# A change to a kernel

A Trainium2 kernel in raw Bass. Each change is traced through the code before it is run; then its result is given, and at the end why.

## The inputs

From the reference program:

~~~python
kernel_name = 'mk_xattn_ffn_d2_seqx_r8_28faa9'
~~~

The reference program's inputs, by name, type and shape:

~~~text
x: float32 [4, 512, 128]
ctx_1024: float32 [4, 77, 128]
mask_BxSxS2_ik0: int32 [4, 512, 77]
L0_xattn_fm_w: float32 [8, 8]
L0_xattn_fm_b: float32 [8]
L0_xattn_fc_w: float32 [128, 256]
L0_xattn_fc_b: float32 [128]
L0_ffn_gate_W: float32 [128, 8]
L0_ffn_W1: float32 [8, 128, 64]
L0_ffn_b1: float32 [8, 64]
L0_ffn_W2: float32 [8, 64, 128]
L0_ffn_b2: float32 [8, 128]
L0_ffn_Ws1: float32 [128, 64]
L0_ffn_bs1: float32 [64]
L0_ffn_Ws2: float32 [64, 128]
L0_ffn_bs2: float32 [128]
L0_ffn_route_scale: float32 []
L1_xattn_Wq: float32 [128, 128]
L1_xattn_bq: float32 [128]
L1_xattn_Wk: float32 [128, 128]
L1_xattn_bk: float32 [128]
L1_xattn_Wv: float32 [128, 128]
L1_xattn_bv: float32 [128]
L1_xattn_Wo: float32 [128, 128]
L1_xattn_bo: float32 [128]
L1_ffn_gate_w: float32 [8, 128]
L1_ffn_gate_up_w: float32 [8, 1024, 128]
L1_ffn_down_w: float32 [8, 128, 512]
~~~

## The kernel

This version passes the check below. Parts that the changes do not touch are left out, as marked.

~~~python
from contextlib import ExitStack
import concourse.bass as bass
from concourse import mybir
F32 = mybir.dt.float32
F32R = mybir.dt.float32r
BF16 = mybir.dt.bfloat16
I32 = mybir.dt.int32
ALU = mybir.AluOpType
ACT = mybir.ActivationFunctionType
AX = mybir.AxisListType
P = 128
NB, SEQ, D = 4, 512, 128
NI = SEQ // P
KEYS = 77
HEADS, HD, FD = 16, 8, 16
GH = 4
NG = HEADS // GH
GK = GH * KEYS
R = P // GH
E0, H0 = 8, 64
E1, F1 = 8, 512
NT = NB * NI
CH = 2
ROWS = NT * P
NBLK = CH * NT + E1 - 1
EPS = 1e-5
BIG = 3.0e38
SCALE = float(D) ** -0.5
UNUSED = -1.0e4
RING = 4
STEPS = NB * NG
def maxima(G, part):
    if part == 2:
        return [(NB - 1, n) for n in range(NI)] if G == 2 * NG - 1 else []
    if G < 2 * NG:
        b, n = G // NG + 1, NI * (G % NG) + 2 * part
    elif G < 3 * NG - 1:
        b, n = NB - 1, NI * (G % NG + 1) + 2 * part
    else:
        return []
    return [(b, n), (b, n + 1)]
TURN_MAX = {NG - 1: 1, 2 * NG - 1: 2, 3 * NG - 2: 3}
TURN_KEYS = {2: 1, NG: 2, 2 * NG + 1: 3}
TURN_XN = {1: 2, NG + 1: 3}
EARLY = 2
GR = 32
FC_ROW = 3 * E0 + 1
BR = 3 * GR
HOT_DVE = 27
VAL_DVE = 8
XR = 4
UNROLL = 8
PACK = 6
LOOP0 = 4
LOOP1 = LOOP0 + (NBLK - 1 - LOOP0) // UNROLL * UNROLL
def two_layer_kernel(nc, A, out):
    with ExitStack() as ctx:
        def sem(name):
            return ctx.enter_context(nc.semaphore(name))
        def sb(name, shape, dt=F32, at=ctx):
            return at.enter_context(nc.sbuf_tensor(name, shape, dt))
        ps = ctx.enter_context(nc.psum_tensor("ps", [P, 8, 512], F32))
        bank = [ps[:, i, :] for i in range(8)]
# ... lines 64 to 69 left out
        ident = sb("ident", [P, P])
# ... lines 71 to 77 left out
        W2 = pack1[:, E0 * H0 + H0 + E0:E0 * H0 + H0 + E0 + 4 * D].rearrange("p (c d) -> p c d", c=4)
        b1 = pack1[:, E0 * H0 + H0 + E0 + 4 * D:E0 * H0 + H0 + E0 + 4 * D + 4]
        Ws2 = sb("Ws2", [P, D])
# ... lines 81 to 83 left out
        b2s = sb("b2s", [BR, D], BF16)
# ... lines 85 to 110 left out
        l0 = ExitStack()
        qs = sb("qs", [P, NB, NG, SEQ], at=l0)
        qh = sb("qh", [P, 2, NG, SEQ], F32R, at=l0)
        kst = sb("kst", [P, NG, NB * KEYS + P - KEYS], at=l0)
        kb = sb("kb", [P, NB, NG, GK], F32R, at=l0)
        Vx = sb("Vx", [P, NB, NG * P], at=l0)
        ex = sb("ex", [P, RING, 2, SEQ], at=l0)
        oT = sb("oT", [P, 2, SEQ], at=l0)
        ctxT = sb("ctxT", [P, NB * KEYS], at=l0)
        pack0 = sb("pack0", [P, P + 2 + GH], at=l0)
# ... lines 121 to 126 left out
        KT = sb("KT", [P, NB * KEYS], at=l0)
        VT = sb("VT", [P, NB * KEYS], at=l0)
        mx = sb("mx", [P, 2, NI, HEADS], at=l0)
        mT = sb("mT", [HEADS, 2, SEQ], at=l0)
        rec = sb("rec", [P, 2, NI, GH], at=l0)
        on = sb("on", [P, 2, NI, HEADS * FD], at=l0)
        onT = sb("onT", [P, NI, 2, P], at=l0)
        l0.close()
        mlp = ExitStack()
        hraw = sb("hraw", [P, 2, SEQ], at=mlp)
        hg = sb("hg", [P, 2, 4, SEQ], at=mlp)
        hs = sb("hs", [P, 2, SEQ // 2], at=mlp)
        gT3 = sb("gT3", [BR, NB, SEQ], BF16, at=mlp)
        mlp.close()
        r_hot = sb("r_hot", [P, CH * NT, P], BF16)
        b_val = sb("b_val", [P, CH * NT, 2, NBLK], BF16)
        slots = ExitStack()
        b_hot = sb("b_hot", [P, CH * NT, NBLK], BF16, at=slots)
        slots.close()
        gl = sb("gl", [P, 2, F1])
        hh = sb("hh", [P, 2, F1])
        hhT = sb("hhT", [P, 2, 4, P])
        xg = sb("xg", [P, XR, D])
        xghi = sb("xghi", [P, 2, P], F32R)
        xglo = sb("xglo", [P, 2, P], F32R)
        yb = sb("yb", [P, 2, D])
        sc = sb("sc", [P, 2, NI, KEYS])
        scm = sb("scm", [P, 2, NI])
        pr = sb("pr", [P, NB, NI, KEYS])
        prT = sb("prT", [KEYS, 2, SEQ])
        srec = sb("srec", [P, 2, NI])
        uphi = sb("uphi", [P, E1 * 2 * F1], F32R)
        dnT = sb("dnT", [P, E1 * F1])
        onehot = sb("onehot", [P, CH, NT, E1])
        wgt = sb("wgt", [P, CH, NT])
        cnt = sb("cnt", [P, NT + 1, E1], BF16)
        lower = sb("lower", [P, P], BF16)
        onesb = sb("onesb", [P, P], BF16)
        before = sb("before", [P, E1, E1])
        iota_n = sb("iota_n", [P, E1, NT])
        iota_k = sb("iota_k", [P, NBLK])
        iota_r = sb("iota_r", [P, P], BF16)
        tile_q = sb("tile_q", [P, CH * NT], BF16)
        p_one = sb("p_one", [P, 1])
        pad_row = sb("pad_row", [P, NBLK])
        m_n = sb("m_n", [P, E1])
        m_cmp = sb("m_cmp", [P, E1, NT])
        m_nb = sb("m_nb", [P, E1])
        m_bb = sb("m_bb", [P, E1])
        m_ce = sb("m_ce", [P, E1])
        m_lt = sb("m_lt", [P, E1, E1])
        m_at = sb("m_at", [P, NT, E1])
        m_pos = sb("m_pos", [P, CH * NT])
        m_posi = sb("m_posi", [P, 3, CH * NT], I32)
# ... lines 181 to 192 left out
        xn_dram = nc.dram_tensor("xn_dram", (ROWS, D), F32, kind="Internal").ap()
        y_dram = nc.dram_tensor("y_dram", (CH * ROWS + NBLK * P, D), F32, kind="Internal").ap()
        XT3 = (5, 0, 5, 0)
        def load_sem(name):
            return sem("ld_" + name)
        ld_x = [load_sem(f"x{b}") for b in range(NB)]
        ld_l0, ld_ctx, ld_w, ld_small, ld_mask = (load_sem(n) for n in ("l0", "ctx", "w", "small", "mask"))
        ld_up = [load_sem(f"up{e}") for e in range(E1)]
        ld_dn = [load_sem(f"dn{e}") for e in range(E1)]
        stored = sem("stored")
        pool_ident, pool_const, pool_moe, pool_mask, pool_pad, pool_kb = (
            sem("pool_" + n) for n in ("ident", "const", "moe", "mask", "pad", "kb"))
        pool_rstd, pool_bias = sem("pool_rstd"), sem("pool_bias")
        dve_zero, pool_zero, pool_qh = sem("dve_zero"), sem("pool_zero"), sem("pool_qh")
        dve_link = sem("dve_link")
        dve_bz, pe_kz, act_kst, pe_vt, act_vx = (sem(n) for n in ("dve_bz", "pe_kz", "act_kst", "pe_vt", "act_vx"))
        pe_fold, dve_fold = sem("pe_fold"), sem("dve_fold")
        dve_mv, dve_xn, pe_xT, xT_ready = sem("dve_mv"), sem("dve_xn"), sem("pe_xT"), sem("act_xT")
        pe_z, act_qs = sem("pe_z"), sem("act_qs")
        pe_max, dve_max, pe_nmT, act_mT = (sem(n) for n in ("pe_max", "dve_max", "pe_nmT", "act_mT"))
        shifted = [[sem(f"shifted{h}{g}") for g in range(NG)] for h in range(2)]
        pe_sc, act_ex, pe_av, act_oT, pe_T, dve_on, pe_onT, act_onT, pe_fc = (
            sem(n) for n in ("pe_sc", "act_ex", "pe_av", "act_oT", "pe_T", "dve_on", "pe_onT", "act_onT", "pe_fc"))
        dve_x = sem("dve_x")
        pe_lg, act_lg, dve_g, pe_gT, dve_gT, pe_G, pe_h, act_h, dve_hg, pe_y = (
            sem(n) for n in ("pe_lg", "act_lg", "dve_g", "pe_gT", "dve_gT", "pe_G", "pe_h", "act_h", "dve_hg", "pe_y"))
        pe_s1, dve_s1, act_s1, pe_pT, act_pT, pe_o1 = (sem(n) for n in ("pe_s1", "dve_s1", "act_s1", "pe_pT", "act_pT", "pe_o1"))
        act_hi, dve_lo = sem("act_hi"), sem("dve_lo")
        dve_cnt, pe_rank, dve_hot, pe_inv, dve_idx = (sem(n) for n in ("dve_cnt", "pe_rank", "dve_hot", "pe_inv", "dve_idx"))
        pe_xg, dve_xg, pe_up, act_gl, dve_h, pe_hT, act_hT, pe_y1, dve_y1 = (
            sem(n) for n in ("pe_xg", "dve_xg", "pe_up", "act_gl", "dve_h", "pe_hT", "act_hT", "pe_y1", "dve_y1"))
        dve_posf, dve_bhot, dve_rhot, pool_rhot = (sem(n) for n in ("dve_posf", "dve_bhot", "dve_rhot", "pool_rhot"))
        dve_bval, act_bval, pool_bval = (sem(n) for n in ("dve_bval", "act_bval", "pool_bval"))
        xn_stored = sem("xn_stored")
        gathered = [sem(f"gathered{r}") for r in range(XR)]
        scattered = [sem("scattered0"), sem("scattered1")]
        y_loaded = [sem(f"y_loaded{b}") for b in range(NB)]
        act_y, dve_y, dve_out = sem("act_y"), sem("dve_y"), sem("dve_out")
        x_dram = A["x"].rearrange("b (p i) d -> b p i d", p=P)
        out_dram = out.rearrange("b (p i) d -> b p i d", p=P)
        mask_dram = A["mask_BxSxS2_ik0"].rearrange("b (p i) k -> b p i k", p=P)
        xn_rows = xn_dram.rearrange("(p n) d -> p n d", p=P)
        y_rows = y_dram[0:CH * ROWS, :].rearrange("(p c n) d -> p c n d", p=P, c=CH)
        def row(name):
            return A[name].rearrange("(a n) -> a n", a=1)
        def col(name):
            return A[name].rearrange("(n a) -> n a", a=1)
        def everywhere(name, n=P):
            return A[name].partition_broadcast(n)
        block = ctx.enter_context(nc.Block())
        N_SMALL = 8
        @block.sync
        def _(sp):
# ... lines 246 to 254 left out
            for u in range(2):
                sp.dma_start(Ws2[u * H0:u * H0 + H0, :], A["L0_ffn_Ws2"]).then_inc(ld_small, 16)
                sp.dma_start(bs1[u * H0:u * H0 + H0, :], col("L0_ffn_bs1")).then_inc(ld_small, 16)
            sp.dma_start(b2[:, :], A["pack3"]).then_inc(ld_small, 16)
            sp.dma_start(route_scale[:, :], A["L0_ffn_route_scale"].partition_broadcast(P)).then_inc(ld_small, 16)
            for b in range(NB):
                sp.dma_start(mask_i[:, b, :].rearrange("p (i k) -> p i k", i=NI), mask_dram[b]).then_inc(ld_mask, 16)
            def up_weights(e):
                sp.dma_start(uplo[:, 2 * F1 * e:2 * F1 * (e + 1)].bitcast(F32), A["up"][e]).then_inc(ld_up[e], 16)
# ... lines 264 to 288 left out
        def wide(ap, *shape):
            return ap.to_broadcast(list(shape))
        @block.gpsimd
        def _(g):
            link = [0]
            def ordered(ins):
                link[0] += 1
                ins.then_inc(pool_const, 1)
                g.wait_ge(pool_const, link[0])
            def band(t, pattern, mult, width, base=0):
                ordered(g.affine_select(out=t, in_=t, compare_op=ALU.is_ge, fill=0.0, base=base,
                                        pattern=pattern, channel_multiplier=mult))
                ordered(g.affine_select(out=t, in_=t, compare_op=ALU.is_ge, fill=0.0, base=width - 1 - base,
                                        pattern=[[-s, n] for s, n in pattern], channel_multiplier=-mult))
            def layernorm_rstd(k, b):
                g.wait_ge(dve_mv, k * NB + b + 1)
                ordered(g.tensor_scalar(rstd[:, b, :], mv[:, b, :, 1], EPS, None, ALU.add))
                g.tensor_tensor(rstd[:, b, :], rstd[:, b, :], neghalf[:, :], ALU.pow).then_inc(pool_rstd, 1)
            ordered(g.memset(ident[:, :], 1.0))
            band(ident[:, :], [[-1, P]], 1, 1)
            g.tensor_copy(identb[:, :], ident[:, :]).then_inc(pool_ident, 1)
            ordered(g.memset(neghalf[:, :], -0.5))
            g.memset(Vx[:, :, :], 0.0)
            g.memset(kst[:, :, NB * KEYS:], 0.0).then_inc(pool_zero, 1)
            def spread_keys(b, g0, g1):
                n = g1 - g0
                g.tensor_tensor(kb[:, b, g0:g1, :].bitcast(F32R).rearrange("p g (j k) -> p g j k", j=GH),
                                wide(kst[:, g0:g1, b * KEYS:(b + 1) * KEYS].unsqueeze(2), P, n, GH, KEYS),
                                wide(maskJ[:, :].unsqueeze(1).unsqueeze(3), P, n, GH, KEYS), ALU.mult).then_inc(pool_kb, 1)
            def round_queries(b, q):
                if b >= 2:
                    g.wait_ge(pe_max, HEADS * (b - 1))
                g.wait_ge(act_qs, NG * b + q + 1)
                g.tensor_copy(qh[:, b % 2, q, :], qs[:, b, q, :]).then_inc(pool_qh, 1)
# ... lines 323 to 379 left out
            def const(t, value=None, **iota):
                if value is not None:
                    ordered(g.memset(t, value))
                else:
                    ordered(g.iota(t, allow_small_or_imprecise_dtypes=True, **iota))
# ... lines 385 to 397 left out
            g.iota(pad_row[:, :], pattern=[[P, NBLK]], base=CH * ROWS + CH * NT, channel_multiplier=1,
                   allow_small_or_imprecise_dtypes=True).then_inc(pool_pad, 1)
            def gather(k):
                if k >= XR:
                    g.wait_ge(pe_xg, k - XR + 1)
                g.indirect_dma_start(xg[:, k % XR, :], None, xn_dram,
                                     bass.IndirectOffsetOnAxis(ap=src_row[:, k:k + 1], axis=0)).then_inc(gathered[k % XR], 16)
            def scatter(k):
                g.wait_ge(dve_y1, k + 1)
                g.indirect_dma_start(y_dram, bass.IndirectOffsetOnAxis(ap=dst_row[:, k:k + 1], axis=0),
                                     yb[:, k % 2, :], None).then_inc(scattered[k % 2], 16)
# ... lines 409 to 424 left out
        def _(v):
            link = [0]
            def step(ins):
                link[0] += 1
                ins.then_inc(dve_link, 1)
            def settle():
                v.wait_ge(dve_link, link[0])
            def layernorm_stats(b):
                for i in range(NI):
                    step(v.bn_stats(stats[:, b, i, :], x[:, b, i, :]))
                settle()
                for i in range(NI):
                    ins = v.bn_aggr(mv[:, b, i, :], stats[:, b, i, :])
                    if i < NI - 1:
                        step(ins)
                settle()
                ins.then_inc(dve_mv, 1)
            def layernorm_apply(k, b):
                v.wait_ge(pool_rstd, k * NB + b + 1)
                for i in range(NI):
                    v.tensor_scalar(xn[:, b, i, :], x[:, b, i, :], mv[:, b, i, 0:1], rstd[:, b, i:i + 1],
                                    ALU.subtract, ALU.mult).then_inc(dve_xn, 1)
            def first_best(t0, t1, src, best, onehot_):
                t, n = slice(t0, t1), t1 - t0
                def w(i):
                    return wide(r_m[:, i, t].unsqueeze(2), P, n, E0)
# ... lines 451 to 460 left out
            def second_best(t0, t1):
                t = slice(t0, t1)
                step(v.scalar_tensor_tensor(out=r_a[:, t, :], in0=r_o1[:, t, :], scalar=-BIG, in1=r_s[:, t, :],
                                            op0=ALU.mult, op1=ALU.add))
                settle()
                first_best(t0, t1, r_a, 2, r_o2)
            def best_weights(t0, t1):
                m, t = r_m, slice(t0, t1)
                step(v.tensor_tensor(m[:, 4, t], m[:, 0, t], m[:, 2, t], ALU.add))
                settle()
                step(v.reciprocal(m[:, 5, t], m[:, 4, t]))
                settle()
                step(v.tensor_tensor(m[:, 0, t], m[:, 0, t], m[:, 5, t], ALU.mult))
                step(v.tensor_tensor(m[:, 2, t], m[:, 2, t], m[:, 5, t], ALU.mult))
                settle()
            def max_of(b, n):
                g, i = divmod(n, NI)
                v.wait_ge(pe_max, HEADS * b + n + 1)
                if n == 0 and b >= 2:
                    v.wait_ge(pe_nmT, NG + b - 2)
                v.tensor_reduce(mx[:, b % 2, i, GH * g:GH * g + GH],
                                bank[4 + n % 2][:, 0:GK].rearrange("p (j k) -> p j k", j=GH), AX.X, ALU.max).then_inc(dve_max, 1)
            def normalise(G):
                b, g = divmod(G, NG)
                v.wait_ge(pe_T, G + 1)
                if b >= 2 and g == 0:
                    v.wait_ge(pe_onT, NI * (b - 1))
                o = bank[7].rearrange("p (i j r) -> p i j r", i=NI, j=GH)
                step(v.reciprocal(rec[:, G % 2, :, :], o[:, :, :, FD]))
                settle()
                v.tensor_tensor(on[:, b % 2, :, GH * FD * g:GH * FD * (g + 1)].rearrange("p i (j f) -> p i j f", j=GH),
                                o[:, :, :, 0:FD], wide(rec[:, G % 2, :, :].unsqueeze(3), P, NI, GH, FD),
                                ALU.mult).then_inc(dve_on, 1)
            def fold(n):
                v.wait_ge(pe_fold, n + 1)
                if n < 2:
                    v.tensor_scalar((KT, VT)[n][:, :], bank[4][:, 0:NB * KEYS], bqkv[:, 1 + n:2 + n], None, ALU.add).then_inc(dve_fold, 1)
                elif n < 4:
                    v.tensor_copy((keyA, keyc)[n - 2][:, :], bank[4][:, 0:NB * KEYS]).then_inc(dve_fold, 1)
                else:
                    v.wait_ge(ld_small, 16 * N_SMALL)
                    v.tensor_tensor(Vo[:, :, 0:D], bank[4][0:KEYS, :].rearrange("k (b d) -> k b d", b=NB),
                                    wide(bo[0:KEYS, :].unsqueeze(1), KEYS, NB, D), ALU.add).then_inc(dve_fold, 1)
            def gate_scores(part, t0, t1):
                t = slice(t0, t1)
                v.wait_ge(act_lg, part + 1)
                step(v.tensor_scalar(r_s[:, t, :], r_s[:, t, :], 1.0, None, ALU.add))
                settle()
                step(v.reciprocal(r_s[:, t, :], r_s[:, t, :]))
                settle()
                step(v.tensor_scalar(r_s[:, t, :], r_s[:, t, :], route_scale[:, 0:1], None, ALU.mult))
                settle()
            def gate_parts(t0, t1):
                t, n = slice(t0, t1), t1 - t0
                step(v.tensor_tensor(r_o1[:, t, :], r_o1[:, t, :], wide(r_m[:, 0, t].unsqueeze(2), P, n, E0), ALU.mult))
                step(v.tensor_tensor(r_o2[:, t, :], r_o2[:, t, :], wide(r_m[:, 2, t].unsqueeze(2), P, n, E0), ALU.mult))
                settle()
                step(v.tensor_tensor(g3r[:, t, :], r_o1[:, t, :], r_o2[:, t, :], ALU.add))
                settle()
                v.wait_ge(pool_moe, 1)
# ... lines 521 to 529 left out
            def attention_out(b):
                v.wait_ge(pe_fc, b + 1)
                v.tensor_tensor(x[:, b, :, :].rearrange("p i d -> p (i d)"), bank[0 if b == NB - 2 else 7],
                                x[:, b, :, :].rearrange("p i d -> p (i d)"), ALU.add).then_inc(dve_x, 1)
                v.wait_ge(dve_x, b + 1)
                layernorm_stats(b)
            v.memset(ex[P // 2:P, 0:RING // 2, :, :], 0.0).then_inc(dve_zero, 1)
# ... lines 537 to 559 left out
                    v.wait_ge(ld_x[NB - 1], 16)
                    layernorm_stats(NB - 1)
                if g == 0 and b + 2 < NB:
                    layernorm_apply(0, b + 2)
                if b == NB - 1:
                    fold(g)
                if b >= 2 and g == 0 and G < STEPS:
                    attention_out(b - 2)
                if b >= 2 and g == 1 and G < STEPS:
                    layernorm_apply(1, b - 2)
                if G == STEPS - 3:
                    gate_scores(0, 0, NI)
                    first_best(0, NI, r_s, 0, r_o1)
                if G == STEPS - 2:
                    second_best(0, NI)
                    best_weights(0, NI)
                if G == STEPS - 1:
                    gate_parts(0, NI)
            def copy_gates(b):
                v.wait_ge(pe_gT, b + 1)
                v.tensor_copy(gT3[:, b, :], bank[7 if b >= 2 else 5].bitcast(BF16)[0:BR, 0:SEQ]).then_inc(dve_gT, 1)
            def gated(b, c):
                n = 4 * b + c
                if c == 0 and b >= 2:
                    v.wait_ge(pe_y, b - 1)
                v.wait_ge(act_h, 5 * b + c + 1)
                v.wait_ge(pe_G, n + 1)
                v.tensor_tensor(hg[:, b % 2, c, :], hraw[:, n % 2, :], bank[3 + n % 2], ALU.mult).then_inc(dve_hg, 1)
            def moe_out(b):
                v.wait_ge(pe_y, b + 1)
                xs = x[:, b, :, :].rearrange("p (a i) d -> p a (i d)", a=2)
                v.tensor_tensor(xs, ps[:, 5:7, 0:2 * D], xs, ALU.add).then_inc(dve_x, 1)
                v.wait_ge(dve_x, NB + b + 1)
                layernorm_stats(b)
            def low_weights(e):
                cols = slice(2 * F1 * e, 2 * F1 * (e + 1))
                v.wait_ge(act_hi, e + 1)
                v.tensor_tensor(uplo[:, cols], uplo[:, cols].bitcast(F32), uphi[:, cols].bitcast(F32), ALU.subtract)\
                    .then_inc(dve_lo, 1)
            normalise(STEPS - 2)
            copy_gates(0)
            fold(NG)
            normalise(STEPS - 1)
            gated(0, 0)
            gate_scores(1, NI, 2 * NI)
            first_best(NI, 2 * NI, r_s, 0, r_o1)
            gated(0, 1)
            attention_out(2)
            second_best(NI, 2 * NI)
            gated(0, 2)
            best_weights(NI, 2 * NI)
            gated(0, 3)
            layernorm_apply(1, 2)
            gate_parts(NI, 2 * NI)
            attention_out(3)
            copy_gates(1)
# ... lines 616 to 624 left out
            copy_gates(2)
            moe_out(0)
            for c in range(4):
                gated(2, c)
            layernorm_apply(2, 0)
            low_weights(0)
            low_weights(1)
            moe_out(1)
            copy_gates(3)
            for c in range(4):
# ... lines 635 to 637 left out
            low_weights(3)
            moe_out(2)
            def softmax_shift(b):
                v.wait_ge(pe_s1, b + 1)
# ... lines 642 to 645 left out
                step(v.tensor_tensor(s, bank[1 + b % 2][:, 0:NI * KEYS].rearrange("p (i k) -> p i k", i=NI),
                                     maskb[:, b, :].rearrange("p (i k) -> p i k", i=NI), ALU.add))
                settle()
                step(v.tensor_reduce(scm[:, b % 2, :], s, AX.X, ALU.max))
# ... lines 650 to 652 left out
            def attention1_out(b):
                v.wait_ge(pe_o1, b + 1)
                o = ps[:, 6:8, 0:2 * (D + 1)].rearrange("p a (i d) -> p a i d", i=2)
                step(v.reciprocal(srec[:, b % 2, :].rearrange("p (a i) -> p a i", a=2), o[:, :, :, D]))
                settle()
                for t in range(NI):
                    ins = v.scalar_tensor_tensor(out=x[:, b, t, :], in0=o[:, t // 2, t % 2, 0:D], scalar=srec[:, b % 2, t:t + 1],
                                                 in1=x[:, b, t, :], op0=ALU.mult, op1=ALU.add)
                    if t < NI - 1:
                        step(ins)
                ins.then_inc(dve_x, 1)
                settle()
                v.wait_ge(dve_x, 2 * NB + b + 1)
                layernorm_stats(b)
            softmax_shift(0)
# ... lines 668 to 693 left out
            best_weights(0, NT)
            v.tensor_tensor(cnt[:, 0:NT, :], r_o1[:, :, :], r_o2[:, :, :], ALU.add).then_inc(dve_cnt, 1)
            step(v.tensor_copy(onehot[:, 0, :, :], r_o1[:, :, :]))
            step(v.tensor_copy(onehot[:, 1, :, :], r_o2[:, :, :]))
# ... lines 698 to 767 left out
            def split_xg(k, s):
                v.wait_ge(pe_xg, k + 1)
                v.tensor_copy(xghi[:, s, :], bank[7][:, 0:P]).then_inc(dve_xg, 1)
                v.wait_ge(dve_xg, 2 * k + 1)
                v.tensor_tensor(xglo[:, s, :], bank[7][:, 0:P], xghi[:, s, :].bitcast(F32), ALU.subtract).then_inc(dve_xg, 1)
            def gate_up(k, s, first=False):
                v.wait_ge(act_gl, k + 1)
                if not first:
                    v.wait_ge(pe_hT, k - 1)
                v.tensor_tensor(hh[:, s, :], gl[:, s, :], bank[2 + s], ALU.mult).then_inc(dve_h, 1)
            def copy_y(k, s, first=False):
                v.wait_ge(pe_y1, k + 1)
                if not first:
                    v.wait_ge(scattered[s], 8 * k - 8 * s)
                v.tensor_copy(yb[:, s, :], bank[6][:, 0:D]).then_inc(dve_y1, 1)
            def block_step(k, s, first=False):
                split_xg(k + 1, 1 - s)
                copy_y(k - 2, s, first)
                gate_up(k, s)
# ... lines 787 to 800 left out
            for b in range(NB):
                v.wait_ge(y_loaded[b], 16)
                for i in range(NI):
                    v.scalar_tensor_tensor(out=x[:, b, i, :], in0=yc[:, b, 0, i, :], scalar=wgt[:, 0, b * NI + i:b * NI + i + 1],
                                           in1=x[:, b, i, :], op0=ALU.mult, op1=ALU.add).then_inc(dve_y, 1)
                v.wait_ge(dve_y, (b + 1) * NI)
                v.wait_ge(act_y, (b + 1) * NI)
                v.tensor_tensor(x[:, b, :, :], x[:, b, :, :], yc[:, b, 1, :, :], ALU.add).then_inc(dve_out, 1)
        @block.scalar
        def _(s):
            def copy_xT(k, b, src):
                s.wait_ge(pe_xT, k * NB + b + 1)
                s.activation(xnT[:, b, :], src, ACT.Copy).then_inc(xT_ready, 1)
            s.wait_ge(ld_l0, 16)
            s.activation(warm[:, 0:1], fmb, ACT.Exp)
            s.wait_ge(dve_bz, 1)
            s.wait_ge(pe_kz, 1)
            def keys(g):
                s.activation(kst[:, g, 0:NB * KEYS], bank[3 + g][:, 0:NB * KEYS], ACT.Exp, bias=bz[:, 0:1], scale=sgn)\
                    .then_inc(act_kst, 1)
            def copy_vx(b):
                s.wait_ge(pe_vt, b + 1)
                s.activation(Vx[0:KEYS, b, :], bank[6 if b == 0 else 7][0:KEYS, :], ACT.Copy).then_inc(act_vx, 1)
            def queries(b, g0, n):
                s.wait_ge(pe_z, b + 1)
                s.activation(qs[:, b, g0:g0 + n, :], ps[:, g0:g0 + n, :], ACT.Exp, bias=bz[:, 0:1], scale=sgn).then_inc(act_qs, n)
            def copy_mT0(g):
                s.wait_ge(pe_nmT, g + 1)
                if g >= 2:
                    s.wait_ge(shifted[0][g - 2], 16)
                s.activation(mT[0:GH, g % 2, :], bank[7][0:GH, :], ACT.Copy, scale=-1.0).then_inc(act_mT, 1)
            def copy_mT(b):
                s.wait_ge(pe_nmT, NG + b)
                if b <= 2:
                    s.wait_ge(shifted[0][NG - 1 if b == 1 else NG - 2], 16)
                s.activation(mT[:, b % 2, :], bank[4][0:HEADS, :], ACT.Copy, scale=-1.0).then_inc(act_mT, 1)
            def copy_oT(G):
                s.wait_ge(pe_av, G + 1)
                if G >= 2:
                    s.wait_ge(pe_T, G - 1)
                s.activation(oT[:, G % 2, :], bank[6], ACT.Copy).then_inc(act_oT, 1)
            def copy_onT(b, pair):
                s.wait_ge(pe_onT, b * NI + 2 * pair + 2)
                s.activation(onT[:, 2 * pair:2 * pair + 2, :, :].rearrange("p i a t -> p (i a t)"),
                             bank[7], ACT.Copy).then_inc(act_onT, 2)
            for g in range(NG - 1):
                keys(g)
# ... lines 848 to 859 left out
            def gate_exp(part, t0, t1):
                s.wait_ge(pe_lg, part + 1)
                s.activation(r_s[:, t0:t1, :],
                             bank[5 if part < EARLY else 0][:, t0 * E0:t1 * E0].rearrange("p (i e) -> p i e", i=t1 - t0),
                             ACT.Exp, scale=-1.0).then_inc(act_lg, 1)
            for G in range(STEPS):
# ... lines 866 to 872 left out
                if G < STEPS:
                    for h in range(2):
# ... lines 875 to 878 left out
                        if p >= RING:
                            s.wait_ge(pe_av, (p - RING) // 2 + 1)
                        s.activation(ex[0:KEYS, p % RING, :, :], ps[0:KEYS, 2 * h:2 * h + 2, :], ACT.Exp, scale=SCALE).then_inc(act_ex, 1)
                if G < 2:
                    copy_mT0(2 + G)
# ... lines 884 to 892 left out
                    copy_onT(b - 1, g - 2)
                if G == STEPS - 5:
                    copy_xT(1, 0, bank[5])
                if G == STEPS - 4:
                    gate_exp(0, 0, NI)
                if G == STEPS - 2:
                    copy_xT(1, 1, bank[5])
                if G == STEPS - 1:
                    gate_exp(1, NI, 2 * NI)
            s.wait_ge(ld_small, 16 * N_SMALL)
            def high_weights(e):
                cols = slice(2 * F1 * e, 2 * F1 * (e + 1))
                s.wait_ge(ld_up[e], 16)
                s.activation(uphi[:, cols], uplo[:, cols].bitcast(F32), ACT.Copy).then_inc(act_hi, 1)
            def gelu0(b, c):
                n = 5 * b + c
                s.wait_ge(pe_h, n + 1)
                if c < 4:
                    m = 4 * b + c
                    if m >= 2:
                        s.wait_ge(dve_hg, m - 1)
                    s.activation(hraw[:, m % 2, :], bank[1 + n % 2], ACT.Gelu, bias=b1[:, c:c + 1]).then_inc(act_h, 1)
                else:
                    if b >= 2:
                        s.wait_ge(pe_y, b - 1)
                    s.activation(hs[:, b % 2, :], bank[1 + n % 2][:, 0:SEQ // 2], ACT.Gelu, bias=bs1[:, 0:1]).then_inc(act_h, 1)
            for b in range(NB):
                for c in range(5):
                    gelu0(b, c)
                    if b == 0 and c == 0:
                        copy_oT(STEPS - 1)
                    if b == 0 and c in (2, 3):
                        copy_onT(NB - 1, c - 2)
                    if b == 1 and c in (0, 1):
                        copy_xT(1, EARLY + c, bank[0])
                    if b == 1 and c == 4:
                        gate_exp(EARLY, EARLY * NI, NT)
                if b < NB - 1:
                    high_weights(2 * b)
                    high_weights(2 * b + 1)
            def softmax_exp(b):
                s.wait_ge(dve_s1, b + 1)
                s.activation(pr[:, b], sc[:, b % 2], ACT.Exp, scale=-SCALE).then_inc(act_s1, 1)
            def copy_probs(b):
                s.wait_ge(pe_pT, b + 1)
                if b >= 2:
                    s.wait_ge(pe_o1, b - 1)
                s.activation(prT[:, b % 2, :], bank[3][0:KEYS, :], ACT.Copy).then_inc(act_pT, 1)
            copy_xT(2, 0, bank[0])
            high_weights(6)
            copy_xT(2, 1, bank[0])
            high_weights(7)
            softmax_exp(0)
            copy_probs(0)
            copy_xT(2, 2, bank[0])
            softmax_exp(1)
            copy_probs(1)
            copy_xT(2, 3, bank[0])
            softmax_exp(2)
            copy_xT(3, 0, bank[XT3[0]])
            copy_probs(2)
            softmax_exp(3)
            copy_xT(3, 1, bank[XT3[1]])
            copy_probs(3)
            copy_xT(3, 2, bank[XT3[2]])
            copy_xT(3, 3, bank[XT3[3]])
            s.wait_ge(dve_g, EARLY + 2)
            s.activation(r_s[:, :, :], r_a[:, :, :], ACT.Exp).then_inc(act_lg, 1)
            s.wait_ge(dve_bhot, 1)
            s.activation(b_val[:, :, 1, :], b_hot[:, :, :], ACT.Copy, scale=p_one[:, 0:1]).then_inc(act_bval, 1)
            def gelu(k, s_, first=False):
                s.wait_ge(pe_up, k + 1)
                if not first:
                    s.wait_ge(dve_h, k - 1)
                s.activation(gl[:, s_, :], bank[s_], ACT.Gelu).then_inc(act_gl, 1)
            def copy_hT(k, s_, first=False):
                s.wait_ge(pe_hT, k + 1)
                if not first:
                    s.wait_ge(pe_y1, k - 1)
                s.activation(hhT[:, s_, :, :].rearrange("p c t -> p (c t)"), bank[4], ACT.Copy).then_inc(act_hT, 1)
            gelu(0, 0, first=True)
            for k in range(1, LOOP0):
                gelu(k, k % 2, first=k < 2)
# ... lines 976 to 985 left out
            for b in range(NB):
                s.wait_ge(y_loaded[b], 16)
                for i in range(NI):
                    s.activation(yc[:, b, 1, i, :], yc[:, b, 1, i, :], ACT.Copy,
                                 scale=wgt[:, 1, b * NI + i:b * NI + i + 1]).then_inc(act_y, 1)
        @block.tensor
        def _(pe):
            def mm(out_, lhsT, rhs, start=True, stop=True):
                return pe.matmul(out_, lhsT, rhs, start=start, stop=stop, skip_group_check=True)
            def transpose_xn(k, b, dst):
                for i in range(NI):
                    pe.wait_ge(dve_xn, (k * NB + b) * NI + i + 1)
                    ins = pe.transpose(dst[:, i * P:(i + 1) * P], xn[:, b, i, :], ident[:, :])
                ins.then_inc(pe_xT, 1)
            def spread(src, cols, n, bank0):
                for g in range(NG):
                    ins = mm(bank[bank0 + g][:, 0:n], Wz[R * g:R * g + R, :], src[R * g:R * g + R, cols])
                return ins
            def turn_keys(b, dst):
                for g in range(NG):
                    ins = pe.transpose(dst[0:KEYS, g * P:(g + 1) * P], kst[:, g, b * KEYS:(b + 1) * KEYS], ident[:, :])
                ins.then_inc(pe_vt, 1)
            def queries(b):
                pe.wait_ge(xT_ready, b + 1)
                if b == 1:
                    pe.wait_ge(act_qs, NG)
                elif b >= 2:
                    pe.wait_ge(act_ex, 2 * (NG * (b - 2) + 3))
                spread(xnT[:, b, :], slice(0, SEQ), SEQ, 0).then_inc(pe_z, 1)
            def fill(n):
                for _ in range(n):
                    mm(bank[7], identb[:, :], wide(identb[:, :].unsqueeze(1), P, 4, P))
            def max_job(b, n):
# ... lines 1019 to 1028 left out
                if k >= 2:
                    pe.wait_ge(dve_max, k - 1)
                mm(bank[4 + n % 2][:, 0:GK], qh[:, b % 2, g, i * P:(i + 1) * P], kb[:, b, g, :]).then_inc(pe_max, 1)
            def turn_max0(g):
                pe.wait_ge(dve_max, NI * (g + 1))
                if g >= 1:
                    pe.wait_ge(act_mT, g)
                for i in range(NI):
                    ins = pe.transpose(bank[7][0:GH, i * P:(i + 1) * P], mx[:, 0, i, GH * g:GH * g + GH], ident[:, :])
                ins.then_inc(pe_nmT, 1)
            def turn_max(b):
                pe.wait_ge(dve_max, HEADS * (b + 1))
                for i in range(NI):
                    ins = pe.transpose(bank[4][0:HEADS, i * P:(i + 1) * P], mx[:, b % 2, i, :], ident[:, :])
                ins.then_inc(pe_nmT, 1)
# ... lines 1044 to 1057 left out
            def values(G):
                b, g = divmod(G, NG)
                pe.wait_ge(act_ex, 2 * G + 2)
                if g == 0:
                    pe.wait_ge(act_vx, b + 1)
                if G >= 1:
                    pe.wait_ge(act_oT, G)
                for j in range(GH):
                    ins = mm(bank[6][R * j:R * j + R, :], Vx[:, b, g * P + R * j:g * P + R * j + R],
                             ex[:, (2 * G + j // 2) % RING, j % 2, :])
                ins.then_inc(pe_av, 1)
            def turn_values(G):
# ... lines 1070 to 1081 left out
                if 2 <= b < NB and g == 1:
                    pe.wait_ge(dve_x, b - 1)
                for i in range(NI):
                    ins = pe.transpose(bank[7][:, i * P:(i + 1) * P], oT[:, G % 2, i * P:(i + 1) * P], ident[:, :])
                ins.then_inc(pe_T, 1)
            def turn_on(b, pair, dst):
                for i in range(2):
                    for a in range(2):
                        at = (2 * i + a) * P
                        ins = pe.transpose(dst[:, at:at + P], on[:, b % 2, 2 * pair + i, a * P:(a + 1) * P], ident[:, :])
                ins.then_inc(pe_onT, 2)
            def project(b, dst):
                pe.wait_ge(ld_w, 16)
                pe.wait_ge(pool_bias, 1)
                pe.wait_ge(act_onT, (b + 1) * NI)
                for i in range(NI):
                    for a in range(2):
                        mm(dst[:, i * D:(i + 1) * D], onT[:, i, a, :], fcT[:, a, :], a == 0, False)
                    ins = mm(dst[:, i * D:(i + 1) * D], wide(onecol[:, 0:1], BR, P), b2s[:, :], False, True)
                ins.then_inc(pe_fc, 1)
            def gate_logits(b, last, dst):
                pe.wait_ge(ld_small, 16 * N_SMALL)
                pe.wait_ge(xT_ready, NB + b + 1)
                for i in range(NI):
                    at = (b * NI + i) * E0
                    ins = mm(dst[:, at:at + E0], xnT[:, b, i * P:(i + 1) * P], gate0)
                if last:
                    ins.then_inc(pe_lg, 1)
# ... lines 1110 to 1128 left out
            pe.wait_ge(ld_ctx, 16)
            spread(ctxT, slice(0, NB * KEYS), NB * KEYS, 3).then_inc(pe_kz, 1)
            fill(2)
            transpose_xn(0, 0, bank[0])
# ... lines 1133 to 1153 left out
            for G in range(STEPS):
# ... lines 1155 to 1184 left out
                if G in TURN_XN:
                    if G == 1:
                        pe.wait_ge(act_mT, NG)
                    else:
                        pe.wait_ge(dve_on, G - 1)
                    transpose_xn(0, TURN_XN[G], bank[7])
# ... lines 1191 to 1204 left out
            def turn_gates(b):
                pe.wait_ge(dve_g, min(b, EARLY) + 1)
                if b == 0:
                    pe.wait_ge(act_lg, EARLY)
                elif b == 2:
                    pe.wait_ge(dve_x, NB)
                else:
                    pe.wait_ge(dve_gT, b)
                dst = bank[7 if b >= 2 else 5].bitcast(BF16)
                for i in range(NI):
                    ins = pe.transpose(dst[0:BR, i * P:(i + 1) * P],
                                       g3[:, b * NI + i].rearrange("p t c -> p (t c)"), identb[:, :])
                ins.then_inc(pe_gT, 1)
            def hidden(b, c):
                n = 5 * b + c
                if n >= 2:
                    pe.wait_ge(act_h, n - 1)
                if c < 4:
                    ins = mm(bank[1 + n % 2], W1[:, c * P:(c + 1) * P], xnT[:, b, :])
                else:
                    for u in range(2):
                        ins = mm(bank[1 + n % 2][u * H0:u * H0 + H0, 0:SEQ // 2], Ws1,
                                 xnT[:, b, u * (SEQ // 2):(u + 1) * (SEQ // 2)])
                ins.then_inc(pe_h, 1)
            def spread_gates(b, c):
                m = 4 * b + c
                if c == 0:
                    pe.wait_ge(dve_gT, b + 1)
                if m == 1:
                    pe.wait_ge(dve_fold, NG + 1)
                if m >= 2:
                    pe.wait_ge(dve_hg, m - 1)
                mm(bank[3 + m % 2], selG[:, c, :], gT3[:, b, :]).then_inc(pe_G, 1)
            def moe_out(p):
                pe.wait_ge(dve_hg, 4 * p + 4)
                pe.wait_ge(act_h, 5 * p + 5)
                if p >= 1:
                    pe.wait_ge(dve_x, NB + p)
                for i in range(NI):
                    o = bank[5 + i // 2][:, i % 2 * D:(i % 2 + 1) * D]
                    tok = slice(i * P, (i + 1) * P)
                    half = slice(i // 2 * H0, i // 2 * H0 + H0)
                    for c in range(4):
                        mm(o, hg[:, p % 2, c, tok], W2[:, c, :], c == 0, False)
                    mm(o, hs[half, p % 2, i % 2 * P:(i % 2 + 1) * P], Ws2[half, :], False, False)
                    ins = mm(o, gT3[:, p, tok], b2s[:, :], False, True)
                ins.then_inc(pe_y, 1)
            pe.wait_ge(pool_moe, 1)
            pe.wait_ge(ld_small, 16 * N_SMALL)
            pe.wait_ge(act_ex, 2 * STEPS)
            hidden(0, 0)
            values(STEPS - 1)
            turn_values(STEPS - 2)
            hidden(0, 1)
            turn_gates(0)
            fold(NG)
            turn_values(STEPS - 1)
            hidden(0, 2)
            spread_gates(0, 0)
            pe.wait_ge(act_onT, (NB - 1) * NI)
            project(NB - 2, bank[0])
            spread_gates(0, 1)
            hidden(0, 3)
            pe.wait_ge(dve_on, STEPS)
            turn_on(NB - 1, 0, bank[7])
            spread_gates(0, 2)
            hidden(0, 4)
            pe.wait_ge(act_onT, (NB - 1) * NI + 2)
            turn_on(NB - 1, 1, bank[7])
            spread_gates(0, 3)
            project(NB - 1, bank[7])
            hidden(1, 0)
            turn_gates(1)
            pe.wait_ge(dve_x, NB - 1)
            transpose_xn(1, EARLY, bank[0])
            hidden(1, 1)
            spread_gates(1, 0)
            hidden(1, 2)
            spread_gates(1, 1)
            pe.wait_ge(xT_ready, NB + EARLY + 1)
            transpose_xn(1, NB - 1, bank[0])
            hidden(1, 3)
            spread_gates(1, 2)
            hidden(1, 4)
            spread_gates(1, 3)
            pe.wait_ge(xT_ready, 2 * NB)
            for e in range(EARLY, NB):
                gate_logits(e, e == NB - 1, bank[0])
            moe_out(0)
            for b in range(2, NB):
                for c in range(5):
                    hidden(b, c)
                    if c == 1:
                        turn_gates(b)
                    if c == 2:
                        spread_gates(b, 0)
                    if c >= 2:
                        spread_gates(b, c - 1)
                if b == NB - 1:
                    pe.wait_ge(act_lg, EARLY + 1)
                    transpose_xn(2, 0, bank[0])
                moe_out(b - 1)
            def scores1(b):
                pe.wait_ge(xT_ready, 2 * NB + b + 1)
                if b < 2:
                    pe.wait_ge(act_h, 5 * NB)
                else:
                    pe.wait_ge(dve_s1, b - 1)
                for i in range(NI):
                    o = bank[1 + b % 2][:, i * KEYS:(i + 1) * KEYS]
                    ins = mm(o, xnT[:, b, i * P:(i + 1) * P], keyA[:, b * KEYS:(b + 1) * KEYS])
                ins.then_inc(pe_s1, 1)
            def turn_xn2(b):
                pe.wait_ge(xT_ready, 2 * NB + b)
                transpose_xn(2, b, bank[0])
            def turn_probs(b):
                pe.wait_ge(act_s1, b + 1)
                if b >= 1:
                    pe.wait_ge(act_pT, b)
                else:
                    pe.wait_ge(dve_hg, 4 * NB)
                for i in range(NI):
                    ins = pe.transpose(bank[3][0:KEYS, i * P:(i + 1) * P], pr[:, b, i, :], ident[:, :])
                ins.then_inc(pe_pT, 1)
            def values1(b):
                pe.wait_ge(act_pT, b + 1)
                pe.wait_ge(pool_mask, 1)
                pe.wait_ge(dve_x, 2 * NB + b)
                for t in range(NI):
                    pair, i = divmod(t, 2)
                    ins = mm(bank[6 + pair][:, i * (D + 1):(i + 1) * (D + 1)],
                             prT[:, b % 2, t * P:(t + 1) * P], Vo[:, b, :])
                ins.then_inc(pe_o1, 1)
            def turn_xn3(b):
                pe.wait_ge(xT_ready, 3 * NB + max(b - 1, 0))
                transpose_xn(3, b, bank[XT3[b]])
            def expert_logits(b):
                pe.wait_ge(xT_ready, 3 * NB + b + 1)
                for i in range(NI):
                    at = (b * NI + i) * E1
                    ins = mm(bank[4][:, at:at + E1], xnT[:, b, i * P:(i + 1) * P], gate1)
                if b == NB - 1:
                    ins.then_inc(pe_lg, 1)
            scores1(0)
            turn_xn2(1)
            moe_out(NB - 1)
            scores1(1)
            turn_probs(0)
            turn_xn2(2)
            scores1(2)
            values1(0)
            turn_probs(1)
            turn_xn2(3)
            scores1(3)
            values1(1)
            turn_xn3(0)
            turn_probs(2)
            values1(2)
            turn_xn3(1)
            expert_logits(0)
            turn_probs(3)
            values1(3)
            turn_xn3(2)
            expert_logits(1)
            turn_xn3(3)
            expert_logits(2)
            expert_logits(3)
            pe.wait_ge(dve_x, 3 * NB)
            pe.wait_ge(pool_pad, 1)
            pe.wait_ge(dve_cnt, 1)
            rank = bank[6][:, 0:(NT + 1) * E1]
            mm(rank, lower[:, :], cnt[:, :, :].rearrange("p t e -> p (t e)"), True, False)
            for t in range(NT):
                left = NT - t
                ins = mm(rank[:, (t + 1) * E1:].rearrange("p (t e) -> p t e", e=E1), onesb[:, :],
                         wide(cnt[:, t:t + 1, :], P, left, E1), False, t == NT - 1)
            ins.then_inc(pe_rank, 1)
            pe.wait_ge(dve_bval, 1)
            pe.wait_ge(pool_bval, 1)
            pe.wait_ge(act_bval, 1)
            for n in range(CH * NT):
                if n < HOT_DVE:
                    pe.wait_ge(dve_rhot, n + 1)
                else:
                    pe.wait_ge(pool_rhot, n - HOT_DVE + 1)
                ins = mm(bank[7][:, 0:2 * NBLK], r_hot[:, n, :], b_val[:, n, :, :].rearrange("p a k -> p (a k)"),
                         n == 0, n == CH * NT - 1)
            ins.then_inc(pe_inv, 1)
            def turn_xg(k, r, first=False):
                pe.wait_ge(gathered[r], (k - r) * (16 // XR) + 16)
                if not first:
                    pe.wait_ge(dve_xg, 2 * k)
                pe.transpose(bank[7][:, 0:P], xg[:, r, :], ident[:, :]).then_inc(pe_xg, 1)
            def experts(k):
                packed = pe.value_load(blk_es[0:1, bass.ds(k, 1)], min_val=0, max_val=E1 ** PACK - 1)
                return [((packed // E1 ** j) % E1) * F1 for j in range(PACK)]
            def up(k, s, e, first=False):
                pe.wait_ge(dve_xg, 2 * k + 2)
                if not first:
                    pe.wait_ge(dve_h, k - 1)
                for a in range(2):
                    o = bank[2 * a + s]
                    cols = bass.ds(e * 2 + a * F1, F1)
                    mm(o, xghi[:, s, :], uphi[:, cols], True, False)
                    mm(o, xghi[:, s, :], uplo[:, cols], False, False)
                    ins = mm(o, xglo[:, s, :], uphi[:, cols], False, True)
                ins.then_inc(pe_up, 1)
            def turn_h(k, s, first=False):
                pe.wait_ge(dve_h, k + 1)
                if not first:
                    pe.wait_ge(act_hT, k)
                for c in range(4):
                    ins = pe.transpose(bank[4][:, c * P:(c + 1) * P], hh[:, s, c * P:(c + 1) * P], ident[:, :])
                ins.then_inc(pe_hT, 1)
            def down(k, s, e, first=False):
                pe.wait_ge(act_hT, k + 1)
                if not first:
                    pe.wait_ge(dve_y1, k)
                for c in range(4):
                    ins = mm(bank[6][:, 0:D], hhT[:, s, c, :], dnT[:, bass.ds(e + c * P, P)], c == 0, c == 3)
                ins.then_inc(pe_y1, 1)
            def block_step(k, j, e, e2, first=False):
                s = j % 2
                up(k, s, e)
                turn_xg(k + 1, (j + 1) % XR)
                down(k - 2, s, e2, first)
                turn_h(k - 1, 1 - s)
# ... lines 1432 to 1464 left out
_INS = ["x", "ctx_1024", "mask_BxSxS2_ik0", "L0_ffn_Ws2", "L0_ffn_bs1", "L0_ffn_route_scale", "L1_xattn_bo"]
# ... lines 1466 to 1496 left out
def kernel(**inputs):
# ... lines 1498 to 1507 left out
    for name, a in laid.items():
# ... lines 1509 to 1512 left out
        aps[name] = nc.dram_tensor(f"in_{name}_dram", a.shape, _mybir.dt.from_np(a.dtype), kind="ExternalInput").ap()
    out = nc.dram_tensor("out_0_dram", (NB, SEQ, D), F32, kind="ExternalOutput").ap()
# ... lines 1515 to 1518 left out
~~~

## The check

Each version is built for the chip and then run in the instruction-level simulator with its race detector on. The run must end, and the outputs must be finite and agree with the reference within bounds. A version can fail by a data race, a semaphore race, a deadlock, NaN or inf, wrong values, a read of memory that it has not written, or a refusal by the build. The simulator fills memory that was never written with NaN and refuses most reads of bytes that still belong to an earlier tile. The race detector takes semaphore waits and drains, with what follows from them, as order. Queue order serves between TensorE's matmuls and transposes, except in the row-tile case below; on another engine it does not order a compute instruction's write after an earlier compute instruction's read, whatever the distance. It also counts as data races, when nothing orders them, two engines on one PSUM bank and 32-partition quadrant, reads included; two matmuls from different row tiles of one tiling mode into one bank and quadrant; and two Pool instructions in which different Q7 cores both read or both write the same 16 partitions, the cores being counted from each operand's start partition. A wait on an engine's compute instruction covers its earlier compute instructions. Most reads of SBUF or PSUM bytes last written under another tensor's name are refused, padding included.

## Change 1, to the kernel above

~~~diff
--- before.py
+++ after.py
@@ -153,6 +153,7 @@
         sc = sb("sc", [P, 2, NI, KEYS])
         scm = sb("scm", [P, 2, NI])
         pr = sb("pr", [P, NB, NI, KEYS])
+        yT = sb("yT", [P, SEQ])
         prT = sb("prT", [KEYS, 2, SEQ])
         srec = sb("srec", [P, 2, NI])
         uphi = sb("uphi", [P, E1 * 2 * F1], F32R)
@@ -217,6 +218,7 @@
         pe_lg, act_lg, dve_g, pe_gT, dve_gT, pe_G, pe_h, act_h, dve_hg, pe_y = (
             sem(n) for n in ("pe_lg", "act_lg", "dve_g", "pe_gT", "dve_gT", "pe_G", "pe_h", "act_h", "dve_hg", "pe_y"))
         pe_s1, dve_s1, act_s1, pe_pT, act_pT, pe_o1 = (sem(n) for n in ("pe_s1", "dve_s1", "act_s1", "pe_pT", "act_pT", "pe_o1"))
+        pe_yT, act_yT = sem("pe_yT"), sem("act_yT")
         act_hi, dve_lo = sem("act_hi"), sem("dve_lo")
         dve_cnt, pe_rank, dve_hot, pe_inv, dve_idx = (sem(n) for n in ("dve_cnt", "pe_rank", "dve_hot", "pe_inv", "dve_idx"))
         pe_xg, dve_xg, pe_up, act_gl, dve_h, pe_hT, act_hT, pe_y1, dve_y1 = (
@@ -581,14 +583,18 @@
             def gated(b, c):
                 n = 4 * b + c
                 if c == 0 and b >= 2:
-                    v.wait_ge(pe_y, b - 1)
+                    v.wait_ge(pe_yT, b - 1)
                 v.wait_ge(act_h, 5 * b + c + 1)
                 v.wait_ge(pe_G, n + 1)
                 v.tensor_tensor(hg[:, b % 2, c, :], hraw[:, n % 2, :], bank[3 + n % 2], ALU.mult).then_inc(dve_hg, 1)
             def moe_out(b):
                 v.wait_ge(pe_y, b + 1)
-                xs = x[:, b, :, :].rearrange("p (a i) d -> p a (i d)", a=2)
-                v.tensor_tensor(xs, ps[:, 5:7, 0:2 * D], xs, ALU.add).then_inc(dve_x, 1)
+                if b < NB - 1:
+                    xs = x[:, b, :, :].rearrange("p i d -> p (i d)")
+                    v.tensor_tensor(xs, bank[6], xs, ALU.add).then_inc(dve_x, 1)
+                else:
+                    xs = x[:, b, :, :].rearrange("p (a i) d -> p a (i d)", a=2)
+                    v.tensor_tensor(xs, ps[:, 5:7, 0:2 * D], xs, ALU.add).then_inc(dve_x, 1)
                 v.wait_ge(dve_x, NB + b + 1)
                 layernorm_stats(b)
             def low_weights(e):
@@ -914,9 +920,16 @@
                     s.activation(hraw[:, m % 2, :], bank[1 + n % 2], ACT.Gelu, bias=b1[:, c:c + 1]).then_inc(act_h, 1)
                 else:
                     if b >= 2:
-                        s.wait_ge(pe_y, b - 1)
+                        s.wait_ge(pe_yT, b - 1)
                     s.activation(hs[:, b % 2, :], bank[1 + n % 2][:, 0:SEQ // 2], ACT.Gelu, bias=bs1[:, 0:1]).then_inc(act_h, 1)
+            def copy_yT(p):
+                s.wait_ge(pe_yT, p + 1)
+                if p >= 1:
+                    s.wait_ge(pe_y, p)
+                s.activation(yT[:, :], bank[5], ACT.Copy).then_inc(act_yT, 1)
             for b in range(NB):
+                if b >= 2:
+                    copy_yT(b - 2)
                 for c in range(5):
                     gelu0(b, c)
                     if b == 0 and c == 0:
@@ -939,6 +952,7 @@
                     s.wait_ge(pe_o1, b - 1)
                 s.activation(prT[:, b % 2, :], bank[3][0:KEYS, :], ACT.Copy).then_inc(act_pT, 1)
             copy_xT(2, 0, bank[0])
+            copy_yT(NB - 2)
             high_weights(6)
             copy_xT(2, 1, bank[0])
             high_weights(7)
@@ -1249,6 +1263,24 @@
                     mm(o, hs[half, p % 2, i % 2 * P:(i % 2 + 1) * P], Ws2[half, :], False, False)
                     ins = mm(o, gT3[:, p, tok], b2s[:, :], False, True)
                 ins.then_inc(pe_y, 1)
+            def moe_out_T(p):
+                pe.wait_ge(dve_hg, 4 * p + 4)
+                pe.wait_ge(act_h, 5 * p + 5)
+                if p >= 1:
+                    pe.wait_ge(act_yT, p)
+                for c in range(4):
+                    mm(bank[5], W2[:, c, :], hg[:, p % 2, c, :], c == 0, False)
+                for u in range(2):
+                    half = slice(u * H0, u * H0 + H0)
+                    mm(bank[5][:, u * (SEQ // 2):(u + 1) * (SEQ // 2)], Ws2[half, :], hs[half, p % 2, :], False, False)
+                mm(bank[5], b2s[:, :], gT3[:, p, :], False, True).then_inc(pe_yT, 1)
+            def turn_y(p):
+                pe.wait_ge(act_yT, p + 1)
+                if p >= 1:
+                    pe.wait_ge(dve_x, NB + p)
+                for i in range(NI):
+                    ins = pe.transpose(bank[6][:, i * P:(i + 1) * P], yT[:, i * P:(i + 1) * P], ident[:, :])
+                ins.then_inc(pe_y, 1)
             pe.wait_ge(pool_moe, 1)
             pe.wait_ge(ld_small, 16 * N_SMALL)
             pe.wait_ge(act_ex, 2 * STEPS)
@@ -1290,10 +1322,12 @@
             pe.wait_ge(xT_ready, 2 * NB)
             for e in range(EARLY, NB):
                 gate_logits(e, e == NB - 1, bank[0])
-            moe_out(0)
+            moe_out_T(0)
             for b in range(2, NB):
                 for c in range(5):
                     hidden(b, c)
+                    if c == 0:
+                        turn_y(b - 2)
                     if c == 1:
                         turn_gates(b)
                     if c == 2:
@@ -1303,7 +1337,7 @@
                 if b == NB - 1:
                     pe.wait_ge(act_lg, EARLY + 1)
                     transpose_xn(2, 0, bank[0])
-                moe_out(b - 1)
+                moe_out_T(b - 1)
             def scores1(b):
                 pe.wait_ge(xT_ready, 2 * NB + b + 1)
                 if b < 2:
@@ -1347,6 +1381,7 @@
                     ins.then_inc(pe_lg, 1)
             scores1(0)
             turn_xn2(1)
+            turn_y(NB - 2)
             moe_out(NB - 1)
             scores1(1)
             turn_probs(0)
~~~

### Trace

1. The diff, in order.
   - New SBUF tensor `yT` [P, SEQ] F32, 2 KiB per partition.
   - New semaphores `pe_yT`, `act_yT`.
   - DVE `gated`: the reuse wait for `hg` moves from `pe_y` to `pe_yT`.
   - DVE `moe_out`: for b<3 it reads bank 6 whole; for b=3 it still reads banks 5 and 6, 256 columns each.
   - ACT `gelu0`: the `hs` reuse wait moves to `pe_yT`. New `copy_yT` copies bank 5 to `yT`. It is called before the gelus of b=2 and b=3, and once after `copy_xT(2, 0, bank[0])`.
   - PE: new `moe_out_T` (bank 5, increments `pe_yT`) and `turn_y` (bank 6, increments `pe_y`). `moe_out_T` replaces `moe_out` for p=0,1,2; `turn_y(0)` and `turn_y(1)` follow hidden(2,0) and hidden(3,0); `turn_y(2)` precedes `moe_out(3)`.

2. Shapes in `moe_out_T`. `W2[:, c, :]` is [128,128] and `hg[:, p % 2, c, :]` is [128,512], so the output is [D, tokens] in 512 fp32 columns, one bank. `Ws2[half, :]` is [64,128] and `hs[half, p % 2, :]` is [64,256], landing in columns 256u to 256u+255. hidden(b,4) puts tokens 256u onward on partitions 64u, so the halves match. `b2s` [96,128] with `gT3` [96,512], both BF16, give [128,512]. The algebra is the transpose of the old sum.

3. Accumulation. c=0 has start=True over the full bank and 128 partitions, so it clears the bits and sets all 512 columns. The later matmuls add. No second group starts in bank 5 in between. The values would be right if every write landed in order.

4. Do all writes into bank 5 land in order? The two shared-expert matmuls are
   `half = slice(u * H0, u * H0 + H0)` and
   `mm(bank[5][:, u * (SEQ // 2):(u + 1) * (SEQ // 2)], Ws2[half, :], hs[half, p % 2, :], False, False)`.
   For u=0 the operands start at SBUF partition 0 with K=64; for u=1 they start at partition 64 with K=64. The Trainium skill's TensorE page takes the row tile position from the operands' start partition. These are therefore the two row tiles of the 64-row mode. Both output to all 128 partitions of bank 5, hence the same four quadrants. Disjoint columns do not separate them: the skill's PSUM page says that different row tiles may not access one bank at the same time, that software must synchronise them, and that two such writes raise a collision.

5. Does anything between them order them? In the loop, u=1 directly follows u=0. No `wait_ge` and no `then_inc` lies between, and the only increment, `pe_yT`, is on the later `b2s` matmul. Queue order is excepted across row tiles. The 128-row matmuls of c=0..3 lie before u=0 and the 96-row one after u=1, so neither stands between the pair.

6. How did the old `moe_out` handle this? It used `o = bank[5 + i // 2]` with `half = slice(i // 2 * H0, ...)`: half 0 went to bank 5 and half 1 to bank 6. The row tiles were separated by bank, and the remaining `moe_out(NB - 1)` still does that. `spread` likewise sends its row tiles R*g to `bank[bank0 + g]`. The new block merges both halves into bank 5. This is a conflict on each of p=0,1,2.

7. Could a deadlock come before it? moe_out_T(0) waits for dve_hg≥4 and act_h≥5, both from block 0, with no `act_yT` wait. Block 0's gelus and `gated(0, *)` depend on nothing new, since the altered waits apply only for b>=2. PE reaches it after the gate logits of blocks 2 and 3, as before. So the first pair is issued.

8. Later ordering, for completeness.
   - ACT copy_yT(0) waits pe_yT≥1; PE turn_y(0), after hidden(2,0), waits act_yT≥1. hidden(2,0) is n=10 and needs act_h≥9, which precedes copy_yT(0) on ACT. hidden(2,1) needs act_h≥10, also from block 1. No cycle appears.
   - moe_out_T(1) waits dve_hg≥8, act_h≥10, act_yT≥1. DVE gated(2,0) needs only pe_yT≥1. Then copy_yT(1) waits pe_yT≥2 and pe_y≥1.
   - turn_y(1) waits act_yT≥2 and dve_x≥5, the latter from DVE moe_out(0), queued before gated(2,*).
   - The last: moe_out_T(2) waits act_yT≥2; copy_yT(2) waits pe_yT≥3 and pe_y≥2; turn_y(2) waits act_yT≥3 and dve_x≥6; moe_out(3) waits dve_x≥7, given by DVE moe_out(2) after pe_y≥3. All are reachable on the printed lines.

9. Reuse of `yT`, bank 5 and bank 6. copy_yT(p) overwrites `yT` only after pe_y≥p, the end of turn_y(p-1). moe_out_T(p) rewrites bank 5 only after act_yT≥p. turn_y(p) rewrites bank 6 only after DVE's dve_x≥4+p. moe_out(3) follows turn_y(2), which waited for act_yT≥3, so bank 5 is free. For moe_out_T(0), the last `copy_gates` read of bank 5 is covered by dve_gT≥2 in spread_gates(1,0). These close.

10. `hg` and `hs` for b=2 overwrite b=0's half after pe_yT≥1. That increment sits on the group's last matmul, after all reads of `hg` and `hs`. `yT` is written over all 512 columns before turn_y reads it under the same name. ACT and DVE access to PSUM is legal, and each transpose writes fp32. The SBUF total cannot be formed with allocations left out; `yT` takes 2 KiB per partition.

11. Forecast. The handshakes around `yT` hold on the printed lines. The certain fault is the adjacent pair u=0, u=1 in `moe_out_T`: row tiles at 0 and 64 writing bank 5, all quadrants, with nothing between them. It occurs on any schedule, first at moe_out_T(0). The race detector should report a PSUM data race.

Verdict before the run: it fails with a data race (chance of passing: 4 in 100).

### Result

The version failed with a data race.

~~~text
PsumBankConflict: PSUM bank conflict (core 0): PE WRITE(ps) and the earlier PE WRITE(ps) both use PSUM bank 5, partitions 0-31, and nothing orders them: the earlier instruction is PE instruction #507 and engine PE is only synchronized with PE instructions through #489. PSUM collision: two Tensor Engine matmuls from different row tiles (stationary operands at SBUF partitions 0 and 64, tiling mode 64x128) write the same PSUM bank quadrant (partitions 0-127 and 0-127) without ordering. The PE array runs different row tiles of one tiling mode concurrently; on trn2 this is NRT error 1004 (PSUM_COLLISION) at 4 or more fp32 columns per matmul and silently wrong sums at 1-2 columns.
Prior Instruction I-3147 :  PE Matmult out=[dt.float32@ps_set+2560:[[4096, 128], [1, 256]]] in=[dt.float32@hs_set:[[512, 64], [1, 256]], dt.float32@Ws2_set:[[128, 64], [1, 128]]] start_tensor_calc=False stop_tensor_calc=False tile_size=(64, 128) tile_position=(0, 0) 
Current Instruction I-3148 :  PE Matmult out=[dt.float32@ps_set+2816:[[4096, 128], [1, 256]]] in=[dt.float32@hs_set+32768:[[512, 64], [1, 256]], dt.float32@Ws2_set+8192:[[128, 64], [1, 128]]] start_tensor_calc=False stop_tensor_calc=False tile_size=(64, 128) tile_position=(64, 0) 
~~~

## Trying a fix

Steps 4 and 5 already found this. Instruction I-3147 is `u=0` (SBUF partition 0, columns 0 to 255) and I-3148 is `u=1` (partition 64, columns 256 to 511). Both write bank 5, all quadrants; #507 lies beyond the synchronized #489. A wait on completion can separate them.

~~~diff
--- before.py
+++ after.py
@@ -220,4 +220,5 @@
         pe_s1, dve_s1, act_s1, pe_pT, act_pT, pe_o1 = (sem(n) for n in ("pe_s1", "dve_s1", "act_s1", "pe_pT", "act_pT", "pe_o1"))
         pe_yT, act_yT = sem("pe_yT"), sem("act_yT")
+        pe_half = sem("pe_half")
         act_hi, dve_lo = sem("act_hi"), sem("dve_lo")
         dve_cnt, pe_rank, dve_hot, pe_inv, dve_idx = (sem(n) for n in ("dve_cnt", "pe_rank", "dve_hot", "pe_inv", "dve_idx"))
@@ -1273,5 +1274,9 @@
                 for u in range(2):
                     half = slice(u * H0, u * H0 + H0)
-                    mm(bank[5][:, u * (SEQ // 2):(u + 1) * (SEQ // 2)], Ws2[half, :], hs[half, p % 2, :], False, False)
+                    if u == 1:
+                        pe.wait_ge(pe_half, p + 1)
+                    ins = mm(bank[5][:, u * (SEQ // 2):(u + 1) * (SEQ // 2)], Ws2[half, :], hs[half, p % 2, :], False, False)
+                    if u == 0:
+                        ins.then_inc(pe_half, 1)
                 mm(bank[5], b2s[:, :], gT3[:, p, :], False, True).then_inc(pe_yT, 1)
             def turn_y(p):
~~~

The increment fires when the `u=0` matmul completes, and `u=1` starts only afterwards, for p=0, 1, 2. The counts 1, 2, 3 match one increment per call, and the increment precedes its wait on the same queue, so no deadlock arises. One semaphore is added, with room left on the printed lines. The remaining risk is a race hidden behind the first fault, likely where `yT` shifts the SBUF tensors that overlap the closed `l0` region by 2 KiB. Chance of passing: 85 in 100.

The patched version passed the check.

The pass confirms that one completion wait between the two row tiles cures the fault, and the check found no second one, the `l0` shift included; the patched version was not run on a chip. The order added is what the pair needs in one bank. Given up is any overlap of the two halves, and the b2s matmul queued behind the wait is held too. The printed `spread` and `moe_out(NB - 1)` need no such mend.

## Why change 1 failed

The rule: two matmuls from different row tiles of one tiling mode may not write one PSUM bank and quadrant unless the first has completed, and neither queue order nor disjoint columns supply that. It comes from the check's text, the message and the Trainium skill's PSUM page. Before the change, `bank[5 + i // 2]` kept the halves in two banks. A chip would be harmed: that page measured error 1004 from 4 fp32 columns per matmul, and here there are 256.

The trace in hindsight. The forecast was right, and steps 4 and 5 decided it. Step 8's "needs only pe_yT≥1" is too short: `gated(2, 0)` also waits for act_h≥11 and pe_G≥9. Step 9's `dve_x` wait for bank 6 is guarded by `if p >= 1`, so it speaks for turn_y(1) and turn_y(2) alone. The SBUF total of step 10 rested on left-out allocations; the patched version keeps `yT` and was built, which settles that it fits, and its pass in the simulator also supports the handshakes of steps 7 to 10.

To carry over. Where matmuls from different row tiles of one tiling mode write one PSUM bank and quadrant, as can happen when an output is transposed or regrouped, check each such pair for a completion wait between them, or give the row tiles separate banks; disjoint columns and queue order do not suffice.
